# A change to a kernel

A Trainium2 kernel in raw Bass. Each change is traced through the code before it is run; then its result is given, and at the end why.

## The inputs

From the reference program:

~~~python
kernel_name = 'mk_vit_tower_d1_tok_img1024_r4_b16b6e'
~~~

The reference program's inputs, by name, type and shape:

~~~text
x: float32 [32, 3, 224, 224]
L0_tok_W: float32 [256, 588]
L0_tok_b: float32 [256]
L0_attn_wq: float32 [256, 256]
L0_attn_wk: float32 [256, 64]
L0_attn_wv: float32 [256, 64]
L0_attn_wo: float32 [256, 256]
L0_ffn_clip_x: float32 [1]
L0_ffn_clip_down: float32 [1]
L0_ffn_w_gate: float32 [704, 256]
L0_ffn_w_up: float32 [704, 256]
L0_ffn_w_down: float32 [256, 704]
~~~

## The kernel

This version passes the check below. Parts that the changes do not touch are left out, as marked.

~~~python
from contextlib import ExitStack
import numpy as np
import concourse.bass as bass
from concourse import mybir
F32 = mybir.dt.float32
BF16 = mybir.dt.bfloat16
FP16 = mybir.dt.float16
INT8 = mybir.dt.int8
ALU = mybir.AluOpType
ACT = mybir.ActivationFunctionType
AX = mybir.AxisListType
P = 128
IMAGES, CHANNELS, PATCH, GRID = 32, 3, 14, 16
TOKENS = GRID * GRID
TB = TOKENS // P
D = 256
DC = D // P
# ... lines 18 to 20 left out
HEADS, KV, HD = 16, 4, 16
GROUPS = HEADS // KV
QK = HEADS + KV
QKV_COLS = (HEADS + 2 * KV) * HD
I = 704
IM = -(-I // P)
IH = I - (IM - 1) * P
EPS = 1e-5
QMAX = 127.0
PARTS = ((0, 0), (0, 1), (1, 0))
ROUND = 1.5 * 2.0 ** 23
MASKED = -1e30
# ... lines 33 to 39 stand in the diff
GT = 512
NG = IMAGES * TOKENS // GT
GTT = GT // P
A_HALVES = ((0, 3 * GT), (3 * GT, (IM - 1) * GT + GT // 2))
A_COLS = (IM - 1) * GT + GT // 2
POOL_M = (1, 4)
DVE_M = (0, 2, 3, 5)
class Image:
    def __init__(self, pair, offset):
# ... lines 49 to 51 left out
        self.parity = offset % 2
        self.half = pair + offset // 2
    def __add__(self, k):
        return Image(self.pair, self.offset + k)
    def exists(self):
        return not self.known or 0 <= self.n < IMAGES
# ... lines 58 to 68 left out
def wait(eng, sem, value):
    if isinstance(value, int) and value <= 0:
        return
    eng.wait_ge(sem, value)
JOBS = [("patch", 0), ("out", 0), ("qkv", 0), ("qkv", 1), ("o_t", 0), ("o_t", 1)]
PLACE = {("patch", 0): 3, ("out", 0): -2, ("qkv", 0): 2, ("qkv", 1): 2, ("o_t", 0): -1, ("o_t", 1): -1}
PER_IMAGE = {"patch": 1, "qkv": 2, "o_t": 2, "out": 1}
def vit_layer(nc, x_t, w_emb, w_qkv, w_o, w_gate, w_up, w_down, clips, rope, eye, tri, out):
    with ExitStack() as ctx:
        def sem(name):
            return ctx.enter_context(nc.semaphore(name))
        def sb(name, shape, dt):
            return ctx.enter_context(nc.sbuf_tensor(name, shape, dt))
        act_all = sb("act_all", [P, NG * A_COLS], F32)
        wg_t = sb("wg_t", [P, DC, I], BF16)[:, :, :]
        wu_t = sb("wu_t", [P, DC, I], BF16)[:, :, :]
        wd_t = sb("wd_t", [P, IM, D], BF16)
        w_scale = sb("w_scale", [P, 2 * IM + DC], F32)
        down_row = sb("down_row", [P, D], F32)
        peak = sb("peak", [P, 32], F32)
        small = sb("small", [P, 18], F32)
        round_bias = small[:, 17:18]
        gate_scale = sb("gate_scale", [P, 2 * IM], F32)
        eye_k = sb("eye_k", [P, P], F32)
        eye_b = sb("eye_b", [P, P], BF16)
        ffn = sb("ffn", [P, 5120], F32)
        H_AT = NG * A_COLS - IMAGES * TB * D
        h_all = act_all[:, H_AT:NG * A_COLS]
        at = [0]
        def part(cols, dt=F32, rows=P):
            words = cols if dt == F32 else cols // 2
            view = act_all[0:rows, at[0]:at[0] + words]
            at[0] += words
            assert at[0] <= H_AT
            return view if dt == F32 else view.bitcast(dt)
        xt = [part(KC * TOKENS).rearrange("p (c t) -> p c t", c=KC) for _ in range(2)]
        x_parts = [part(2 * KC * TOKENS, FP16).rearrange("p (s c t) -> p s c t", s=2, c=KC) for _ in range(2)]
        we = part(2 * KC * D, FP16).rearrange("p (s c e) -> p s c e", s=2, c=KC)
        wqkv = part(2 * DC * QKV_COLS, FP16).rearrange("p (s c e) -> p s c e", s=2, c=DC)
        wo = part(2 * DC * D, FP16).rearrange("p (s c e) -> p s c e", s=2, c=DC)
        raw = act_all[:, NG * A_COLS - KC * D - DC * QKV_COLS - DC * D:NG * A_COLS]
        raw_we = raw[:, 0:KC * D].rearrange("p (c e) -> p c e", c=KC)
        raw_wqkv = raw[:, KC * D:KC * D + DC * QKV_COLS].rearrange("p (c e) -> p c e", c=DC)
        raw_wo = raw[:, KC * D + DC * QKV_COLS:KC * D + DC * QKV_COLS + DC * D].rearrange("p (c e) -> p c e", c=DC)
        h_parts = part(2 * TB * D, FP16).rearrange("p (s e) -> p s e", s=2)
        h_t = part(2 * DC * TOKENS, FP16).rearrange("p (s b c t) -> p s b c t", s=2, b=TB, c=DC)
        qkv = part(TB * QKV_COLS).rearrange("p (b e) -> p b e", b=TB)
        rot_a = part(TB * QK * HD).rearrange("p (b h d) -> p b h d", b=TB, h=QK)
        rot_b = part(TB * QK * HD).rearrange("p (b h d) -> p b h d", b=TB, h=QK)
        qk = part(TB * QK * HD).rearrange("p (b h d) -> p b h d", b=TB, h=QK)
# ... lines 119 to 126 stand in the diff
        diagonals = [p.rearrange("p h (a b) s -> p (h a) b s", a=2)[:, :, 0, :] for p in probs]
        o_sb = part(GROUPS * TOKENS).rearrange("p (g t) -> p g t", g=GROUPS)
        on = part(TB * D).rearrange("p (b e) -> p b e", b=TB)
        on_parts = ffn[:, 4096:4608].bitcast(FP16).rearrange("p (s e) -> p s e", s=2)
        on_t = part(2 * DC * TOKENS, FP16).rearrange("p (s b c t) -> p s b c t", s=2, b=TB, c=DC)
        h1 = [part(TB * D).rearrange("p (b e) -> p b e", b=TB) for _ in range(2)]
        eye_f = part(P)
        eye_h = part(P, FP16)
        tri_f = part(P)
        tri_b = part(P, BF16)
# ... lines 137 to 146 left out
        sums = part(TB * HEADS).rearrange("p (b h a) -> p b h a", b=TB, a=1)
        gate_n = ffn[:, 0:IM * D].rearrange("p (m e) -> p m e", m=IM)
        up_n = ffn[:, IM * D:2 * IM * D].rearrange("p (m e) -> p m e", m=IM)
        gate_q = ffn[:, 2 * IM * D:5 * IM * D // 2].bitcast(BF16).rearrange("p (m e) -> p m e", m=IM)
        up_q = ffn[:, 5 * IM * D // 2:3 * IM * D].bitcast(BF16).rearrange("p (m e) -> p m e", m=IM)
# ... lines 152 to 156 left out
        x8 = [ffn[:, 256 * k:256 * (k + 1)].bitcast(INT8) for k in range(2)]
        xq = [ffn[:, 512 + 512 * k:1024 + 512 * k].bitcast(BF16).rearrange("p (t e) -> p t e", t=GTT)
              for k in range(2)]
        xq_t = [ffn[:, 1536 + 512 * k:2048 + 512 * k].bitcast(BF16).rearrange("p (b c t) -> p b c t", b=GTT, c=DC)
                for k in range(2)]
        silu = [ffn[:, 2560 + 512 * k:3072 + 512 * k] for k in range(3)]
        up_sb = [ffn[:, 4096 + 512 * k:4608 + 512 * k] for k in range(2)]
        scaled = [ffn[:, 1024 * k:1024 * (k + 1)].rearrange("p (t e) -> p t e", t=GTT) for k in range(4)]
# ... lines 165 to 167 left out
        bank = [pair[k // 2][:, 512 * (k % 2):512 * (k % 2 + 1)] for k in range(8)]
        shared = bank[0:2]
        st_bank = bank[2:4]
        max_bank = bank[4:6]
# ... lines 172 to 177 left out
        prep = sem("prep")
        weights_quantised = sem("weights_quantised")
        weights_turned = sem("weights_turned")
        weights_ready = sem("weights_ready")
        xt_loaded = [sem("xt_loaded0"), sem("xt_loaded1")]
        weights_high = sem("weights_high")
        weights_split = sem("weights_split")
        x_high_ready = sem("x_high_ready")
        x_low_ready = sem("x_low_ready")
# ... lines 187 to 193 stand in the diff
        on_turned = [sem("on_turned0"), sem("on_turned1")]
        stats_done = sem("stats_done")
        var_ready = sem("var_ready")
        rstd_ready = sem("rstd_ready")
        h_high_ready = sem("h_high_ready")
        h_low_ready = sem("h_low_ready")
        h_turned = [sem("h_turned0"), sem("h_turned1")]
        centre_done = sem("centre_done")
        centred = sem("centred")
        v_ready = sem("v_ready")
# ... lines 204 to 210 stand in the diff
        unit_reduced = sem("unit_reduced")
        scored = sem("scored")
        exp_done = sem("exp_done")
        masked = sem("masked")
        pv_done = sem("pv_done")
        o_copied = sem("o_copied")
        sums_ready = sem("sums_ready")
        h1_stored = [sem("h1_stored0"), sem("h1_stored1")]
        stats2_done = sem("stats2_done")
# ... lines 220 to 252 left out
        def h_of(img, tb=None):
# ... lines 254 to 258 left out
        def _(sp):
            def load_x(par, n):
                sp.dma_start(xt[par], x_t[n]).then_inc(xt_loaded[par], 16)
            sp.dma_start(raw_we, w_emb).then_inc(emb_loaded, 16)
            load_x(0, 0)
            sp.dma_start(eye_f, eye).then_inc(consts_loaded, 16)
            sp.dma_start(tri_f, tri).then_inc(consts_loaded, 16)
            sp.dma_start(small[:, 0:2], clips).then_inc(consts_loaded, 16)
            sp.dma_start(raw_wqkv, w_qkv).then_inc(consts_loaded, 16)
            sp.dma_start(rope_s.rearrange("p s b h d -> p s b (h d)"), rope).then_inc(consts_loaded, 16)
            load_x(1, 1)
            sp.dma_start(raw_wo, w_o).then_inc(consts_loaded, 16)
            for natural, w in ((gate_n, w_gate), (up_n, w_up)):
                full = (IM - 1) * P
                sp.dma_start(natural[:, 0:IM - 1, :],
                             w[0:full, :].rearrange("(m p) e -> p m e", p=P)).then_inc(ffn_loaded, 16)
                for half in range(2):
                    sp.dma_start(natural[IH * half:IH * (half + 1), IM - 1, :],
                                 w[full:I, :]).then_inc(ffn_loaded, 16)
            def store_h1(n, k):
                sp.wait_ge(read["out"], n + 1)
                sp.dma_start(out_rows[:, bass.ds(n, 1)] if not isinstance(n, int) else out_rows[:, n:n + 1],
                             h1[k].rearrange("p (a t) e -> p a t e", a=1)).then_inc(h1_stored[k], 16)
            sp.dma_start(down_n, w_down.rearrange("(c p) i -> p c i", p=P)).then_inc(ffn_loaded, 16)
            def next_x(n):
                sp.wait_ge(x_high_ready, n - 1)
                sp.wait_ge(x_low_ready, n - 1)
                load_x(n % 2, n)
            def turn_h(n):
                sp.wait_ge(h_low_ready, n + 1)
                if n > 0:
# ... lines 290 to 301 stand in the diff
                sp.wait_ge(unit_reduced, (n + 1) * PAIRS_U)
                if n >= 2:
                    sp.wait_ge(scored, (n - 1) * PAIRS_S)
                for first, last, turned in ((4, 10, first_turned), (0, 4, second_turned)):
                    for tb in range(TB):
                        sp.dma_start_transpose(
                            qk_op[n % 2][:, first:last, tb * P:(tb + 1) * P],
                            stacks[n % 2][:, tb, 2 * first:2 * last, :].rearrange("p h k -> p (h k)")
                        ).then_inc(turned[n % 2], 16)
            def turn_on(n):
                sp.wait_ge(on_low_ready, n + 1)
                if n > 0:
                    sp.wait_ge(done["out"], n)
                sp.dma_start_transpose(on_t.rearrange("p s b c t -> p (s b c) t"),
                                       on_parts.rearrange("p s e -> p (s e)")).then_inc(on_turned[n % 2], 16)
            def step(x):
                early, late = x + 1, x + -1
                if (x + 5).exists():
                    next_x(x.n + 5)
                if (x + 3).exists():
                    turn_h(early.n + 2)
# ... lines 323 to 329 stand in the diff
                    store_h1(late.n - 1, (late.n - 1) % 2)
            for n in range(FIRST_STEP, IMAGES + 3):
                step(Image(0, n))
            for k in range(2):
                sp.wait_ge(h1_stored[k], 8 * IMAGES)
            def turn_x(g, k):
                if g == 0:
                    sp.wait_ge(xq_first_ready, 1)
                else:
                    sp.wait_ge(xq_ready, g)
                if g >= 2:
                    sp.wait_ge(up_done, (g - 1) * IM)
                sp.dma_start_transpose(xq_t[k].rearrange("p b c t -> p (b c) t"),
# ... lines 343 to 345 left out
            for k in range(2):
                sp.wait_ge(xq_turned[k], 8 * NG)
            for slot in range(4):
                sp.wait_ge(y_added[slot], 16 * (NG // 4))
        @block.tensor
        def _(pe):
            def take_bank(img, job):
                at = JOBS.index(job)
                x, back = img + -PLACE[job], 2
                while back < 4 * len(JOBS):
                    turn, place = divmod(at - back, len(JOBS))
                    kind, nth = JOBS[place]
                    last = x + (PLACE[JOBS[place]] + turn)
                    if last.exists():
                        wait(pe, read[kind], last.n * PER_IMAGE[kind] + (nth + 1))
# ... lines 361 to 363 left out
            def patch(x, tb):
# ... lines 365 to 373 left out
                xs = x_parts[z.parity]
                for c in range(KC):
                    k = P if c < KC - 1 else K_LAST
                    for sx, sw in PARTS:
                        mm = pe.matmul(b, xs[0:k, sx, c, tb * P:(tb + 1) * P], we[0:k, sw, c, :],
                                       start=(c == 0 and (sx, sw) == PARTS[0]),
                                       stop=(c == KC - 1 and (sx, sw) == PARTS[-1]))
                if tb == TB - 1:
                    mm.then_inc(done["patch"], 1)
            def project(x, tb):
                z = x + 2
                b = take_bank(z, ("qkv", tb))
                pe.wait_ge(h_turned[z.parity], z.half * 16 + 16)
                if x.known and z.n == 0 and tb == 0:
                    pe.wait_ge(weights_split, 3)
                for c in range(DC):
                    for sx, sw in PARTS:
                        mm = pe.matmul(b[:, 0:QKV_COLS], h_t[:, sx, tb, c, :], wqkv[:, sw, c, :],
                                       start=(c == 0 and (sx, sw) == PARTS[0]),
                                       stop=(c == DC - 1 and (sx, sw) == PARTS[-1]))
                mm.then_inc(done["qkv"], 1)
            def unit_pair(x, p):
                y = x + 1
# ... lines 397 to 428 stand in the diff
            def score_pair(x, i):
                if i == 0:
                    pe.wait_ge(first_turned[x.parity], x.half * 32 + 32)
                if i == PAIRS_S // 2:
                    pe.wait_ge(second_turned[x.parity], x.half * 32 + 32)
                wait(pe, exp_done, x.n * PAIRS_S + i)
                op, k, pair_ = qk_op[x.parity], 8 + i % 2, (i + PAIRS_S // 2) % PAIRS_S
                halves = (slice(0, 64), slice(64, 128))
                for rows, b in zip(halves, st_bank):
                    pe.matmul(b[:, 0:TOKENS], op[rows, k, 0:P], op[rows, pair_, :], start=True, stop=True)
                for rows, b in zip(halves, st_bank):
                    mm = pe.matmul(b[:, TOKENS:3 * P], op[rows, k, P:TOKENS], op[rows, pair_, P:TOKENS],
                                   start=True, stop=True)
                mm.then_inc(scored, 1)
            def attend(x, half):
                pe.wait_ge(masked, x.n * 8 + (4 * half + 4))
                if half == 0:
                    pe.wait_ge(v_ready, x.n + 1)
                wait(pe, o_copied, x.n * 2 + (half - 1))
                b = o_bank[half]
                v = v_aug[x.parity]
                p = probs[half].rearrange("p (g h) k s -> p g h k s", g=2)
                for kv in range(KV):
                    pe.matmul(b[32 * kv:32 * kv + 32, :].rearrange("p (g t) -> p g t", g=2), v[:, 0, kv, :],
                              p[:, :, kv, 0:2, :].rearrange("p g k s -> p g (k s)"), start=True, stop=False,
                              skip_group_check=True)
                for kv in range(KV):
                    mm = pe.matmul(b[32 * kv:32 * kv + 32, :].rearrange("p (g t) -> p g t", g=2)[:, :, P:TOKENS],
                                   v[:, 1, kv, :], p[:, :, kv, 2, :], start=False, stop=True,
                                   skip_group_check=True)
                mm.then_inc(pv_done, 1)
            def o_turn(x, tb):
# ... lines 461 to 464 left out
                for g in range(GROUPS):
                    mm = pe.transpose(b[:, g * P:(g + 1) * P], o_sb[:, g, tb * P:(tb + 1) * P], eye_f)
                mm.then_inc(done["o_t"], 1)
            def out_project(x):
                w = x + -1
                b = take_bank(w, ("out", 0))
                pe.wait_ge(on_turned[w.parity], w.half * 16 + 16)
                for tb in range(TB):
                    for c in range(DC):
                        for sx, sw in PARTS:
                            mm = pe.matmul(b[:, tb * D:(tb + 1) * D], on_t[:, sx, tb, c, :],
                                           wo[:, sw, c, :], start=(c == 0 and (sx, sw) == PARTS[0]),
                                           stop=(c == DC - 1 and (sx, sw) == PARTS[-1]))
                mm.then_inc(done["out"], 1)
            def turn_weights(k):
                pe.wait_ge(weights_quantised, k + 1)
                if k < 2:
                    for c in range(DC):
                        for m in range(IM):
                            rows = P if m < IM - 1 else IH
                            mm = pe.transpose(bank[2 + 2 * k + c][:, m * 64:m * 64 + rows // 2].bitcast(BF16),
                                              (gate_q, up_q)[k][0:rows, m, c * P:(c + 1) * P],
                                              eye_b[0:rows, 0:rows])
                else:
                    for m in range(IM):
                        for c in range(DC):
                            at_ = ((m % 4) * DC + c) * 64
                            b = bank[6 + m // 4]
                            if m < IM - 1:
                                pe.transpose(b[:, at_:at_ + 64].bitcast(BF16), down_q[:, c, m * P:(m + 1) * P],
                                             eye_b[:, :])
                            else:
                                for half in range(2):
                                    pe.transpose(b[IH * half:IH * half + IH, at_:at_ + 64].bitcast(BF16),
                                                 down_q[:, c, m * P:I], eye_b[:, :])
                    for c in range(DC):
                        mm = pe.matmul(bank[7][:, D + c * P:D + (c + 1) * P], ones, down_diag[:, c, :],
                                       start=True, stop=True, skip_group_check=True)
                mm.then_inc(weights_turned, 1)
            def centre_weights():
                pe.wait_ge(consts_ready, 1)
                for c in range(DC):
                    mm = pe.matmul(bank[2][:, 0:QKV_COLS], ones, raw_wqkv[:, c, :], start=(c == 0),
                                   stop=(c == DC - 1))
                mm.then_inc(centre_done, 1)
# ... lines 510 to 562 left out
            def spread_peak(col):
                pe.matmul(bank[1][:, 0:P], small[:, col:col + 1].to_broadcast([P, P]), eye_k[:, :],
                          start=True, stop=True, skip_group_check=True).then_inc(peak_spread, 1)
            pe.wait_ge(scales, 1)
            spread_peak(4)
            def gate_up(half, k):
                g = 2 * half + k
                pe.wait_ge(xq_turned[k], 16 * half + 16)
                xs = xq_t[k]
                for m in range(IM):
                    slot = m % 3
                    for b, w, signal in ((bank[2 + slot], wg_t, gate_done), (bank[5 + slot], wu_t, up_done)):
                        if signal is gate_done:
                            wait(pe, silu_ready, g * IM + (m - 2))
                        elif m in POOL_M:
                            wait(pe, up_copied, g * len(POOL_M) + POOL_M.index(m))
                        else:
                            wait(pe, act_ready, g * len(DVE_M) + (DVE_M.index(m) - 1))
                        if m < IM - 1:
                            for c in range(DC):
                                mm = pe.matmul(b[:, :], w[:, c, m * P:(m + 1) * P], xs[:, :, c, :],
                                               start=(c == 0), stop=(c == DC - 1))
                        else:
                            for half_ in range(2):
                                for c in range(DC):
                                    mm = pe.matmul(b[IH * half_:IH * (half_ + 1), 0:GT // 2], w[:, c, m * P:I],
                                                   xs[:, half_ * (GTT // 2):(half_ + 1) * (GTT // 2), c, :],
                                                   start=(c == 0), stop=(c == DC - 1))
                        mm.then_inc(signal, 1)
# ... lines 592 to 602 left out
            def down(g, k):
                if not isinstance(g, int) or g >= 2:
                    pe.wait_ge(down_scaled, g - 1)
                for m in range(IM):
                    if m % 3 == 0:
                        pe.wait_ge(aq_ready, g * 2 + (m // 3 + 1))
                    for t in range(GTT):
# ... lines 610 to 613 left out
                        else:
                            rows, o = slice(IH * (t // 2), IH * (t // 2) + IH), m * GT + (t % 2) * P
                            lhs, rhs = aq[k][rows, o:o + P], wd_t[rows, m, :]
                        mm = pe.matmul(b, lhs, rhs, start=(m == 0 and t % 2 == 0), stop=(m == IM - 1),
                                       skip_group_check=True)
                mm.then_inc(down_done, 1)
# ... lines 620 to 625 left out
        def _(act):
            def embedded(x):
# ... lines 628 to 630 left out
                act.activation(h_of(z), shared[JOBS.index(("patch", 0)) % 2][:, :],
                               ACT.Copy, scale=1.0 / W_UNIT).then_inc(read["patch"], 1)
                wait(act, h_turned[z.parity - 1], (z + -1).half * 16 + 16)
                act.wait_ge(read["patch"], z.n + 1)
                fence(act)
                act.activation(h_parts[:, 0], h_of(z), ACT.Copy).then_inc(h_high_ready, 1)
            def x_high(x):
# ... lines 638 to 640 left out
                act.wait_ge(xt_loaded[v.parity], v.half * 16 + 16)
                wait(act, done["patch"], v.n - 1)
                act.activation(x_parts[v.parity][:, 0], xt[v.parity], ACT.Copy).then_inc(x_high_ready, 1)
            def projected(x, tb):
                z = x + 2
                act.wait_ge(done["qkv"], z.n * 2 + (tb + 1))
                if tb == 0:
                    act.wait_ge(rstd_ready, z.n + 1)
                    wait(act, rot_a_ready, z.n)
                    wait(act, rot_b_ready, z.n)
                    wait(act, v_ready, z.n)
                act.activation(qkv[:, tb, :], shared[JOBS.index(("qkv", tb)) % 2][:, 0:QKV_COLS],
                               ACT.Copy, scale=rstd[:, tb:tb + 1]).then_inc(read["qkv"], 1)
            def values(x):
                y = x + 1
                act.wait_ge(read["qkv"], y.n * 2 + 2)
                wait(act, pv_done, y.n * 2 - 2)
# ... lines 658 to 675 stand in the diff
            def exp_pair(x, i):
                act.wait_ge(scored, x.n * PAIRS_S + (i + 1))
                if i % 4 == 0:
                    wait(act, pv_done, x.n * 2 + (i // 4 - 1))
                o = 2 * (i % 4)
                act.activation(probs[i // 4][:, o:o + 2, 0:3, :].rearrange("p h k s -> p h (k s)"),
                               pair[1][:, :].rearrange("p (h c) -> p h c", h=2)[:, :, 0:3 * P],
                               ACT.Exp, scale=SCALE).then_inc(exp_done, 1)
            def o_copy(img, b):
                act.wait_ge(pv_done, img.n * 2 + (b + 1))
                if b == 0:
                    wait(act, done["o_t"], img.n * 2)
                act.activation(o_sb[:, 2 - 2 * b:4 - 2 * b, :].rearrange("p g t -> p (g t)"), o_bank[b][:, :],
                               ACT.Copy).then_inc(o_copied, 1)
            def on_high(x):
                w = x + -1
                act.wait_ge(read["o_t"], w.n * 2 + 2)
                wait(act, on_turned[w.parity - 1], (w + -1).half * 16 + 16)
                act.activation(on_parts[:, 0], on.rearrange("p b e -> p (b e)"), ACT.Copy).then_inc(on_high_ready, 1)
            def normalise2(x):
                w = x + -3
                act.wait_ge(shift2_ready, w.n + 1)
                for tb in range(TB):
                    act.activation(h_of(w, tb), h1[w.parity][:, tb, :], ACT.Identity, bias=shift2[:, tb:tb + 1],
                                   scale=rstd2s[:, tb:tb + 1]).then_inc(xn2_ready, 1)
            def weights_turned_copy():
                for k, t in enumerate((wg_t, wu_t)):
                    act.wait_ge(weights_turned, k + 1)
                    for c in range(DC):
                        op = act.activation(t[:, c, :], bank[2 + 2 * k + c][:, 0:I // 2].bitcast(BF16), ACT.Copy)
                op.then_inc(weights_ready, 1)
            act.wait_ge(emb_loaded, 16)
            act.activation(we[:, 0], raw_we, ACT.Copy, scale=W_UNIT).then_inc(weights_high, 1)
            act.wait_ge(xt_loaded[0], 16)
            act.activation(x_parts[0][:, 0], xt[0], ACT.Copy).then_inc(x_high_ready, 1)
            act.wait_ge(consts_loaded, CONSTS)
            act.wait_ge(centred, 1)
            act.activation(wqkv[:, 0], raw_wqkv, ACT.Copy, scale=W_UNIT).then_inc(weights_high, 1)
            act.activation(wo[:, 0], raw_wo, ACT.Copy, scale=W_UNIT).then_inc(weights_high, 1)
            act.activation(small[:, 2:4], small[:, 0:2], ACT.Exp, scale=-1.0).then_inc(sig_ready, 1)
            act.wait_ge(consts_ready, 1)
            def step(x):
# ... lines 718 to 726 left out
                if (x + 1).exists():
                    projected(late, 0)
                    projected(late, 1)
                if (x + -1).exists():
                    exp_pair(late, 2)
                    exp_pair(late, 3)
                if (x + 4).exists():
                    x_high(early)
                if (x + -2).exists():
# ... lines 736 to 743 stand in the diff
                    fill_stack(late)
                if (x + 3).exists():
                    embedded(early)
                if (x + -1).exists():
                    exp_pair(late, 6)
                    o_copy(late, 0)
                    exp_pair(late, 7)
                if (x + -3).exists():
                    normalise2(x)
# ... lines 753 to 756 left out
            def widen_first():
                act.wait_ge(x_first_quantised, 1)
                act.activation(xq[0].rearrange("p t e -> p (t e)"), x8[0], ACT.Copy).then_inc(xq_first_ready, 1)
            def copy_up(g, m):
                j = POOL_M.index(m)
                act.wait_ge(up_done, g * IM + (m + 1))
                wait(act, act_by_pool, g * len(POOL_M) + (j - 1))
                act.activation(up_sb[j], bank[5 + m % 3][:, :], ACT.Copy, scale=gate_scale[:, IM + m:IM + m + 1]
                               ).then_inc(up_copied, 1)
            def pass_b(half, k):
                g = 2 * half + k
                for m in range(IM):
                    cols = GT if m < IM - 1 else GT // 2
                    act.wait_ge(gate_done, g * IM + (m + 1))
                    if m in POOL_M:
                        wait(act, act_by_pool, g * len(POOL_M) + POOL_M.index(m))
                    else:
                        wait(act, act_ready, g * len(DVE_M) + (DVE_M.index(m) - 1))
                    act.activation(silu[m % 3][:, 0:cols], bank[2 + m % 3][:, 0:cols], ACT.Silu,
                                   scale=gate_scale[:, m:m + 1]).then_inc(silu_ready, 1)
# ... lines 777 to 785 left out
            def widen(g, k):
                for half, (lo, hi) in enumerate(A_HALVES):
                    if isinstance(g, int) and g == 0:
                        act.wait_ge(a_quantised, 2)
                    else:
                        act.wait_ge(a_quantised, g * 2 + (half + 1))
                    if half == 0 and (not isinstance(g, int) or g >= 2):
                        act.wait_ge(down_done, g - 1)
                    act.activation(aq[k][:, lo:hi], q8[k][:, lo:hi], ACT.Copy).then_inc(aq_ready, 1)
# ... lines 795 to 800 left out
        def _(pool):
# ... lines 802 to 807 left out
            def rotate(x):
                z = x + 2
                pool.wait_ge(read["qkv"], z.n * 2 + 2)
                wait(pool, qk_ready, z.n)
                pool.tensor_tensor(rot_a, qk_of_qkv, rope_s[:, 0].to_broadcast([P, TB, QK, HD]),
                                   ALU.mult).then_inc(rot_a_ready, 1)
            def rotate_cross(x):
                z = x + 2
                pool.wait_ge(read["qkv"], z.n * 2 + 2)
                wait(pool, qk_ready, z.n)
                for half in range(2):
                    to = slice(8 * half, 8 * half + 8)
                    of = slice(8 - 8 * half, 16 - 8 * half)
                    op = pool.tensor_tensor(rot_b[:, :, :, to], qk_of_qkv[:, :, :, of],
                                            rope_s[:, 1, :, :, to].to_broadcast([P, TB, QK, 8]), ALU.mult)
                op.then_inc(rot_b_ready, 1)
            def flat(t):
# ... lines 825 to 831 stand in the diff
                pool.wait_ge(rot_a_ready, z.n + 1)
                pool.tensor_tensor(flat(qk), flat(rot_a), flat(rot_b), ALU.add).then_inc(qk_ready, 1)
            def x_low(v):
                if v.known and v.n == 0:
                    return
                pool.wait_ge(x_high_ready, v.n + 1)
                pool.tensor_tensor(x_parts[v.parity][:, 1], xt[v.parity], x_parts[v.parity][:, 0],
                                   ALU.subtract).then_inc(x_low_ready, 1)
            def power(ready, n, to, of, signal, rows=None):
                pool.wait_ge(ready, n + 1)
                if rows is not None:
                    wait(pool, rows, n * 2)
# ... lines 844 to 911 left out
        def _(dve):
            steps = [0]
            def link(op):
                steps[0] += 1
                op.then_inc(prep, 1)
                dve.wait_ge(prep, steps[0])
            def weights_low(nth, parts, raw_):
                dve.wait_ge(weights_high, nth)
                flat_ = "p c e -> p (c e)"
                dve.scalar_tensor_tensor(parts[:, 1].rearrange(flat_), raw_.rearrange(flat_), W_UNIT,
                                         parts[:, 0].rearrange(flat_), ALU.mult, ALU.subtract).then_inc(
                                             weights_split, 1)
            dve.memset(ones, 1.0)
            dve.memset(neg_half, -0.5)
            dve.memset(round_bias, ROUND)
# ... lines 927 to 939 stand in the diff
            weights_low(1, we, raw_we)
            dve.wait_ge(x_high_ready, 1)
            dve.tensor_tensor(x_parts[0][:, 1], xt[0], x_parts[0][:, 0], ALU.subtract).then_inc(x_low_ready, 1)
            dve.wait_ge(consts_loaded, CONSTS)
            dve.tensor_copy(eye_b[:, :], eye_f)
            dve.tensor_copy(eye_k[:, :], eye_f)
            dve.tensor_copy(eye_h, eye_f)
            link(dve.tensor_copy(tri_b, tri_f))
            dve.engine_nop().then_inc(consts_ready, 1)
            dve.wait_ge(centre_done, 1)
            for c in range(DC):
                op = dve.scalar_tensor_tensor(raw_wqkv[:, c, :], bank[2][:, 0:QKV_COLS], -1.0 / D, raw_wqkv[:, c, :],
                                              ALU.mult, ALU.add)
            op.then_inc(centred, 1)
            weights_low(2, wqkv, raw_wqkv)
            weights_low(3, wo, raw_wo)
            dve.wait_ge(sig_ready, 1)
            link(dve.tensor_scalar(small[:, 6:8], small[:, 2:4], 1.0, QMAX, ALU.add, ALU.mult))
            link(dve.reciprocal(small[:, 10:12], small[:, 6:8]))
            FFN = ((gate_n, gate_q, IM), (up_n, up_q, IM), (down_n, down_q, DC))
            def quantise_weights(k):
                natural, q, tiles = FFN[k]
                dve.wait_ge(ffn_loaded, FFN_WEIGHTS)
                of = slice(IM * k, IM * k + tiles)
                link(dve.tensor_reduce(w_scale[:, of], natural, AX.X, ALU.max, apply_absolute_value=True))
                link(dve.tensor_scalar(w_scale[:, of], w_scale[:, of], 1.0 / QMAX, None, ALU.mult))
                link(dve.reciprocal(w_inv[:, of], w_scale[:, of]))
# ... lines 967 to 969 left out
                link(op)
                link(dve.tensor_scalar(q, natural, ROUND, QMAX, ALU.subtract, ALU.min))
                if k < 2:
                    dve.engine_nop().then_inc(weights_quantised, 1)
                else:
                    for c in range(DC):
                        op = dve.tensor_scalar(down_diag[:, c, :], eye_f, w_scale[:, 2 * IM + c:2 * IM + c + 1],
                                               None, ALU.mult)
                    op.then_inc(weights_quantised, 1)
            def low(x):
                z = x + 2
                stack = stacks[z.parity]
                dve.wait_ge(stack_filled, z.n + 1)
                fence(dve)
                dve.tensor_tensor(stack[:, :, 0:HEADS, 32:48], qk[:, :, 0:HEADS, :],
                                  stack[:, :, 0:HEADS, 16:32], ALU.subtract)
                dve.tensor_tensor(stack[:, :, HEADS:QK, 0:16], qk[:, :, HEADS:QK, :],
                                  stack[:, :, HEADS:QK, 16:32], ALU.subtract).then_inc(low_ready, 1)
            def reduce_pair(x, p):
                y = x + 1
                to = stacks[y.parity][:, min(p // 2, 1), 0:HEADS, 48].rearrange("p (g k) -> p k g", g=GROUPS)
                to = to[:, 2 * (p % 2):2 * (p % 2) + 2, :]
                n_ = GROUPS
                if p >= 2:
                    to, n_ = to[:, :, 2 * (p // 2 - 1):2 * (p // 2 - 1) + 2], 2
                dve.wait_ge(unit_scored, y.n * PAIRS_U + (p + 1))
                dve.tensor_reduce(to, pair[2][:, :].rearrange("p (k g t) -> p k g t", k=2, g=n_), AX.X,
# ... lines 997 to 1018 left out
            def norm_var(x):
                z = x + 2
                dve.wait_ge(stats_done, z.n * 5 + 4)
                wait(dve, rstd_ready, z.n)
                dve.tensor_scalar(var, mv[:, :, 1], EPS, W_UNIT * W_UNIT, ALU.add, ALU.mult).then_inc(var_ready, 1)
                dve.engine_nop().then_inc(stats_done, 1)
            def o_sums(x):
                w = x + -1
                dve.wait_ge(done["o_t"], w.n * 2 + 2)
                o = pair[0][:, :].rearrange("p (b h d) -> p b h d", b=TB, h=HEADS)
                dve.reciprocal(sums, o[:, :, :, HD:HD + 1]).then_inc(sums_ready, 1)
            def o_normalise(x):
                w = x + -1
                o = pair[0][:, :].rearrange("p (h d) -> p h d", h=TB * HEADS)
                dve.wait_ge(sums_ready, w.n + 1)
                wait(dve, on_high_ready, w.n)
                wait(dve, on_low_ready, w.n)
                dve.tensor_tensor(on.rearrange("p b (h d) -> p (b h) d", h=HEADS), o[:, :, 0:HD],
                                  sums.rearrange("p b h a -> p (b h) a").to_broadcast([P, TB * HEADS, HD]),
                                  ALU.mult).then_inc(read["o_t"], 2)
            def residual(x):
                w = x + -1
                wait(dve, h1_stored[w.parity], w.half * 16)
                wait(dve, xn2_ready, w.n * 2 - 2)
                dve.wait_ge(done["out"], w.n + 1)
                fence(dve)
                dve.scalar_tensor_tensor(h1[w.parity].rearrange("p b e -> p (b e)"),
# ... lines 1046 to 1052 left out
            def norm2_stats(x):
# ... lines 1054 to 1056 left out
                for tb in range(TB):
                    dve.bn_stats(stats2[:, tb, :], h1[w.parity][:, tb, :]).then_inc(stats2_done, 1)
# ... lines 1059 to 1069 left out
            def shift2_of(x):
                w = x + -1
                dve.wait_ge(rstd2_ready, w.n + 1)
                wait(dve, xn2_ready, w.n * 2)
# ... lines 1074 to 1135 left out
            link(dve.tensor_reduce(small[:, 5:6], bank[1][:, 0:P], AX.X, ALU.max))
            link(dve.tensor_scalar(small[:, 6:7], small[:, 5:6], small[:, 10:11], None, ALU.mult))
            link(dve.reciprocal(small[:, 7:8], small[:, 6:7]))
# ... lines 1139 to 1173 left out
            link(dve.engine_nop())
            link(dve.tensor_reduce(small[:, 8:9], peak[:, 0:2 * NG], AX.X, ALU.max))
            dve.engine_nop().then_inc(act_peak, 1)
            dve.wait_ge(peak_spread, 2)
            link(dve.tensor_reduce(small[:, 9:10], bank[1][:, 0:P], AX.X, ALU.max))
            link(dve.tensor_scalar(small[:, 12:13], small[:, 9:10], small[:, 11:12], None, ALU.mult))
            link(dve.reciprocal(small[:, 13:14], small[:, 12:13]))
            dve.engine_nop().then_inc(down_scale_ready, 1)
            def quantise(g, k, half):
                lo, hi = A_HALVES[half]
                if half == 0 and (not isinstance(g, int) or g >= 2):
# ... lines 1185 to 1187 left out
            def scale_down(g, k, slot):
                dve.wait_ge(down_done, g + 1)
                dve.tensor_tensor(scaled[slot], pair[k][:, :].rearrange("p (a e) -> p a e", a=GTT),
                                  down_row[:, :].rearrange("p (a e) -> p a e", a=1).to_broadcast([P, GTT, D]),
                                  ALU.mult).then_inc(down_scaled, 1)
            def pass_c(turn, slot, ahead=True):
                g, k = 4 * turn + slot, slot % 2
                if ahead:
                    quantise(g + 2, k, 0)
                if not isinstance(turn, int) or turn >= 1:
                    dve.wait_ge(y_added[slot], turn * 16)
# ... lines 1199 to 1204 left out
            link(dve.tensor_scalar(down_row[:, :], down_row[:, :], small[:, 12:13], None, ALU.mult))
# ... lines 1206 to 1212 left out
def kernel(**inputs):
# ... lines 1214 to 1218 left out
    px = px.reshape(IMAGES, K_PATCH, TOKENS)
    pad = KC * P - K_PATCH - 1
    px = np.concatenate([px, np.ones((IMAGES, 1, TOKENS), x.dtype), np.zeros((IMAGES, pad, TOKENS), x.dtype)], 1)
    px = px.reshape(IMAGES, KC, P, TOKENS).transpose(0, 2, 1, 3)
# ... lines 1223 to 1227 left out
    half = HD // 2
    freq = (np.float32(1.0) / np.float32(10000.0) ** (np.arange(half, dtype=np.float32) / np.float32(half)))
    ang = np.arange(TOKENS, dtype=np.float32)[:, None] * freq.astype(np.float32)[None, :]
# ... lines 1231 to 1244 left out
    args.append(nc.dram_tensor("out", (IMAGES, TOKENS, D), F32, kind="ExternalOutput").ap())
# ... lines 1246 to 1248 left out
~~~

## The check

Each version is built for the chip and then run in the instruction-level simulator with its race detector on. The run must end, and the outputs must be finite and agree with the reference within bounds. A version can fail by a data race, a semaphore race, a deadlock, NaN or inf, wrong values, a read of memory that it has not written, or a refusal by the build. The simulator fills memory that was never written with NaN and refuses most reads of bytes that still belong to an earlier tile. The race detector takes semaphore waits and drains, with what follows from them, as order. Queue order serves between TensorE's matmuls and transposes, except in the row-tile case below; on another engine it does not order a compute instruction's write after an earlier compute instruction's read, whatever the distance. It also counts as data races, when nothing orders them, two engines on one PSUM bank and 32-partition quadrant, reads included; two matmuls from different row tiles of one tiling mode into one bank and quadrant; and two Pool instructions in which different Q7 cores both read or both write the same 16 partitions, the cores being counted from each operand's start partition. A wait on an engine's compute instruction covers its earlier compute instructions. Most reads of SBUF or PSUM bytes last written under another tensor's name are refused, padding included.

## Change 1, to the kernel above

~~~diff
--- before.py
+++ after.py
@@ -33,7 +33,7 @@
 FAR = 60000.0
 W_UNIT = 64.0
 M_UNIT = 64.0
-MAX_SCALE = 1.0 / 8.0
+MAX_SCALE = 1.0 / 64.0
 SCALE = HD ** -0.5
 PAIRS_U = 6
 PAIRS_S = HEADS // 2
@@ -119,8 +119,10 @@
         qk_of_qkv = qkv[:, :, 0:QK * HD].rearrange("p b (h d) -> p b h d", h=QK)
         rope_s = part(2 * TB * HD).rearrange("p (s b h d) -> p s b h d", s=2, b=TB, h=1)
         stacks = [part(TB * QK * 64, FP16).rearrange("p (b h k) -> p b h k", b=TB, h=QK) for _ in range(2)]
-        max_stack = part(TB * QK * 32, FP16).rearrange("p (b h k) -> p b h k", b=TB, h=QK)
-        max_op = part(5 * TOKENS, FP16).rearrange("p (b g t) -> p b g t", b=TB, g=5)
+        key_stack = part(TB * KV * 64, FP16).rearrange("p (b h k) -> p b h k", b=TB, h=KV)
+        max_q = part(8 * TOKENS, FP16).rearrange("p (b g t) -> p b g t", b=TB, g=8)
+        max_k = [ffn[:, 4608 + 256 * k:4864 + 256 * k].bitcast(FP16).rearrange("p (b g t) -> p b g t", b=TB, g=2)
+                 for k in range(2)]
         qk_op = [part(10 * TOKENS, FP16).rearrange("p (g t) -> p g t", g=10) for _ in range(2)]
         v_aug = [part(TB * KV * 32).rearrange("p (b h d) -> p b h d", b=TB, h=KV) for _ in range(2)]
         probs = [t.rearrange("p (h k s) -> p h k s", h=8, k=4) for t in (part(8 * 4 * P), ffn[:, 0:8 * 4 * P])]
@@ -187,7 +189,8 @@
         on_high_ready = sem("on_high_ready")
         done = {k: sem(f"{k}_done") for k in PER_IMAGE}
         read = {k: sem(f"{k}_read") for k in PER_IMAGE}
-        max_turned = [sem("max_turned0"), sem("max_turned1")]
+        max_first_turned = [sem("max_first_turned0"), sem("max_first_turned1")]
+        max_second_turned = [sem("max_second_turned0"), sem("max_second_turned1")]
         first_turned = [sem("first_turned0"), sem("first_turned1")]
         second_turned = [sem("second_turned0"), sem("second_turned1")]
         on_low_ready = sem("on_low_ready")
@@ -204,7 +207,7 @@
         rot_a_ready = sem("rot_a_ready")
         rot_b_ready = sem("rot_b_ready")
         qk_ready = sem("qk_ready")
-        high_ready = sem("high_ready")
+        key_ready = sem("key_ready")
         low_ready = sem("low_ready")
         stack_filled = sem("stack_filled")
         unit_scored = sem("unit_scored")
@@ -290,12 +293,23 @@
                     sp.wait_ge(done["qkv"], n * 2)
                 sp.dma_start_transpose(h_t.rearrange("p s b c t -> p (s b c) t"),
                                        h_parts.rearrange("p s e -> p (s e)")).then_inc(h_turned[n % 2], 16)
-            def turn_max(n):
-                sp.wait_ge(high_ready, n + 1)
+            def turn_queries(n, tb, turned):
+                sp.dma_start_transpose(max_q[:, tb], stacks[n % 2][:, tb, 0:HEADS, :].rearrange("p h k -> p (h k)")
+                                       ).then_inc(turned[n % 2], 16)
+            def turn_max_first(n):
+                sp.wait_ge(key_ready, n + 1)
+                sp.wait_ge(stack_filled, n + 1)
+                sp.wait_ge(low_ready, n + 1)
+                if n > 0:
+                    sp.wait_ge(unit_scored, (n - 1) * PAIRS_U + 2)
+                sp.dma_start_transpose(max_k[n % 2].rearrange("p b g t -> p (b g) t"),
+                                       key_stack.rearrange("p b h k -> p (b h k)")).then_inc(
+                                           max_first_turned[n % 2], 16)
+                turn_queries(n, 0, max_first_turned)
+            def turn_max_second(n):
                 if n > 0:
                     sp.wait_ge(unit_scored, n * PAIRS_U)
-                sp.dma_start_transpose(max_op.rearrange("p b g t -> p (b g) t"),
-                                       max_stack.rearrange("p b h k -> p (b h k)")).then_inc(max_turned[n % 2], 16)
+                turn_queries(n, 1, max_second_turned)
             def turn_stack(n):
                 sp.wait_ge(stack_filled, n + 1)
                 sp.wait_ge(low_ready, n + 1)
@@ -323,7 +337,8 @@
                 if (x + -1).exists():
                     turn_on(x.n - 1)
                 if (x + 2).exists():
-                    turn_max(x.n + 2)
+                    turn_max_first(x.n + 2)
+                    turn_max_second(x.n + 2)
                 if (x + 1).exists():
                     turn_stack(x.n + 1)
                 if (x + -2).exists():
@@ -397,32 +412,31 @@
                 if x.known and y.n == 0 and p == 0:
                     pe.wait_ge(weights_ready, 2)
                 if p == 0:
-                    pe.wait_ge(max_turned[y.parity], y.half * 16 + 16)
+                    pe.wait_ge(max_first_turned[y.parity], y.half * 32 + 32)
+                if p == 2:
+                    pe.wait_ge(max_second_turned[y.parity], y.half * 16 + 16)
                 wait(pe, unit_reduced, y.n * PAIRS_U + p)
+                keys, halves = max_k[y.parity], (slice(0, 64), slice(64, 128))
                 if p < 2:
                     for g in range(GROUPS):
-                        for j in range(2):
-                            kv = 2 * p + j
-                            rows = slice(32 * kv, 32 * kv + 32)
-                            pe.matmul(max_bank[j][:, g * P:(g + 1) * P], max_op[rows, 0, g, :],
-                                      max_op[rows, 0, 4, :], start=(g == 0), stop=False, skip_group_check=True)
+                        for rows, b in zip(halves, max_bank):
+                            pe.matmul(b[:, g * P:(g + 1) * P], max_q[rows, 0, 2 * g + p, :], keys[rows, 0, p, :],
+                                      start=(g == 0), stop=False, skip_group_check=True)
                 else:
                     for g in range(2):
-                        for j in range(2):
-                            kv = 2 * (p % 2) + j
-                            rows = slice(32 * kv, 32 * kv + 32)
-                            pe.matmul(max_bank[j][:, g * TOKENS:(g + 1) * TOKENS].rearrange("p (b t) -> p b t", b=TB),
-                                      max_op[rows, 1, 2 * (p // 2 - 1) + g, :], max_op[rows, :, 4, :], start=(g == 0),
-                                      stop=False, skip_group_check=True)
-                halves = (slice(0, 64), slice(64, 128)) if p % 2 == 0 else (slice(64, 128), slice(0, 64))
-                for j in range(2):
-                    for t in halves:
+                        for rows, b in zip(halves, max_bank):
+                            pe.matmul(b[:, g * TOKENS:(g + 1) * TOKENS].rearrange("p (b t) -> p b t", b=TB),
+                                      max_q[rows, 1, 2 * (2 * (p // 2 - 1) + g) + p % 2, :], keys[rows, :, p % 2, :],
+                                      start=(g == 0), stop=False, skip_group_check=True)
+                for turn in range(2):
+                    for j in range(2):
+                        t = halves[(j + turn) % 2]
                         if p < 2:
-                            on_diagonal = max_bank[j][t, :].rearrange("p (g t) -> p g t", g=GROUPS)[:, :, t]
+                            on_diagonal = max_bank[j].rearrange("p (g t) -> p g t", g=GROUPS)[:, :, t]
                         else:
-                            on_diagonal = max_bank[j][t, :].rearrange("p (g b t) -> p g b t", g=2, b=TB)[:, :, 1, t]
+                            on_diagonal = max_bank[j].rearrange("p (g b t) -> p g b t", g=2, b=TB)[:, :, 1, t]
                         n_ = GROUPS if p < 2 else 2
-                        mm = pe.matmul(on_diagonal, eye_b[t, t],
+                        mm = pe.matmul(on_diagonal, eye_b[t, :],
                                        tri_b[t, t].rearrange("p (a t) -> p a t", a=1).to_broadcast([64, n_, 64]),
                                        start=False, stop=True, skip_group_check=True)
                 mm.then_inc(unit_scored, 1)
@@ -658,18 +672,15 @@
                 act.activation(v_aug[y.parity][:, :, :, 0:HD],
                                qkv[:, :, QK * HD:QKV_COLS].rearrange("p b (h d) -> p b h d", h=KV),
                                ACT.Copy).then_inc(v_ready, 1)
-            def high(x):
-                z = x + 2
-                act.wait_ge(qk_ready, z.n + 1)
-                wait(act, max_turned[z.parity - 1], (z + -1).half * 16 + 16)
-                act.activation(max_stack[:, :, :, 0:16], qk[:, :, :, :], ACT.Copy, scale=MAX_SCALE).then_inc(
-                    high_ready, 1)
             def fill_stack(x):
                 z = x + 2
                 stack = stacks[z.parity]
                 act.wait_ge(qk_ready, z.n + 1)
                 wait(act, first_turned[z.parity], z.half * 32)
                 wait(act, second_turned[z.parity], z.half * 32)
+                wait(act, max_first_turned[z.parity - 1], (z + -1).half * 32 + 32)
+                act.activation(key_stack[:, :, :, 16:32], qk[:, :, HEADS:QK, :], ACT.Copy, scale=MAX_SCALE).then_inc(
+                    key_ready, 1)
                 act.activation(stack[:, :, :, 16:32], qk[:, :, :, :], ACT.Copy)
                 act.activation(stack[:, :, 0:HEADS, 0:16], qk[:, :, 0:HEADS, :], ACT.Copy)
                 act.activation(stack[:, :, HEADS:QK, 32:48], qk[:, :, HEADS:QK, :], ACT.Copy).then_inc(stack_filled, 1)
@@ -736,8 +747,6 @@
                     on_high(late)
                 if (x + -1).exists():
                     exp_pair(late, 4)
-                if (x + 1).exists():
-                    high(late)
                 if (x + -1).exists():
                     exp_pair(late, 5)
                 if (x + 1).exists():
@@ -825,7 +834,7 @@
                 return t.rearrange("p b h d -> p (b h d)")
             def add_rotated(x):
                 z = x + 2
-                wait(pool, high_ready, z.n)
+                wait(pool, key_ready, z.n)
                 wait(pool, stack_filled, z.n)
                 wait(pool, low_ready, z.n)
                 pool.wait_ge(rot_b_ready, z.n + 1)
@@ -927,13 +936,14 @@
             for k in range(2):
                 link(dve.memset(stacks[k].rearrange("p b h k -> p (b h k)"), 0.0))
                 dve.memset(stacks[k][:, :, HEADS:QK, 48:49], -M_UNIT)
-            link(dve.memset(max_stack.rearrange("p b h k -> p (b h k)"), 0.0))
+            link(dve.memset(key_stack.rearrange("p b h k -> p (b h k)"), 0.0))
             for block_ in range(TOKENS // 64):
-                at_ = max_stack[64 * (block_ % 2):64 * (block_ % 2) + 64, block_ // 2]
+                rows, tb = slice(64 * (block_ % 2), 64 * (block_ % 2) + 64), block_ // 2
                 if block_ < 3:
-                    dve.memset(at_[:, 0:HEADS, 16 + 5 * block_:21 + 5 * block_], -FAR)
+                    for k in range(2):
+                        dve.memset(stacks[k][rows, tb, 0:HEADS, 49 + 5 * block_:54 + 5 * block_], -FAR)
                 if block_ > 0:
-                    dve.memset(at_[:, HEADS:QK, 16:16 + 5 * block_], FAR)
+                    dve.memset(key_stack[rows, tb, :, 49:49 + 5 * block_], FAR)
             for k in range(2):
                 link(dve.memset(v_aug[k].rearrange("p b h d -> p (b h d)"), 0.0))
                 link(dve.memset(v_aug[k][:, :, :, HD:HD + 1], 1.0))
~~~

### Trace

1. The diff in order.
 - `MAX_SCALE` goes from 1/8 to 1/64.
 - `max_stack` and `max_op` become `key_stack`, `max_q` (8 groups per block) and `max_k[2]`, the last in `ffn[:, 4608:5120]`.
 - `max_turned` becomes `max_first_turned` and `max_second_turned`; `high_ready` becomes `key_ready`.
 - SP: `turn_max` becomes `turn_max_first` and `turn_max_second`, which transpose from `stacks`.
 - PE: `unit_pair` goes from 32-row to 64-row operands, and the diagonal mask matmuls change shape and order.
 - ACT: `high` is removed; `fill_stack` writes `key_stack`.
 - Pool: `add_rotated` waits on `key_ready`.
 - DVE: the mask memsets move to columns 49 to 63 of `stacks` and `key_stack`.

2. Scale. Before, both sides were multiplied by 1/8, a product of 1/64. Now only the key carries 1/64, and the product is unchanged. Query columns 0:16 and 32:48 meet `key_stack` columns memset to 0, so only the high-by-high product in 16:32 counts. Column 48 (the old maximum) meets 0. Query columns 49:64 hold -FAR in `stacks`; the stack's own key rows there stay 0 from the memset, so `score_pair` is not disturbed. The last mask slice is 49+10 to 64, inside the 64 columns.

3. Space. `max_k[k]` is 256 words, or 512 fp16, equal to 2·2·128. `on_parts` ends at 4608 and `probs[1]` at 4096, so neither overlaps it. `gate_q` and `up_q` end at 3·6·256 = 4608. Where `down_n`, `down_q`, `down_diag` and `ones` lie is left out. In `act_all`, `max_stack` took 640 words and `max_op` 640; `key_stack` takes 2·4·64/2 = 256 and `max_q` 8·256/2 = 1024. The sum is 1280 both times, with no growth.

4. First fill. Does ACT or a DMA meet bytes not yet set? The zero memsets are linked, and the -FAR and FAR memsets come before a later `link(...)` on `v_aug`, whose wait covers earlier DVE work. `consts_ready` is raised after that, and ACT waits for it before its steps. `turn_max_first` waits `key_ready`, so the DMA follows the memsets too. Closed.

5. Can the query transposes race with writes into `stacks`? For n, `turn_max_first` waits `stack_filled` and `low_ready` at n+1, covering ACT and DVE writers. `reduce_pair` writes column 48 of block 0 for p = 0, 1, after `unit_scored`, which follows PE's wait for `max_first_turned` at half·32+32. Block 1 is written for p ≥ 2, after PE's wait at p = 2 for `max_second_turned`. So each half is read before its column is written.

6. May `fill_stack` for z overwrite a stack still being read by the second query transpose of z-2? It waits `first_turned[z.parity]` at `z.half * 32`. Those DMAs were issued after `unit_reduced` reached (z-1)·6, so PE had passed p = 2 of image z-2, where it waited on that transpose. `key_stack` is covered by the wait on `max_first_turned[z.parity - 1]` at `(z + -1).half * 32 + 32`; z = 0 gives 0 and is skipped, z = 1 gives 32, z = 31 gives 15·32+32 = 512, which is 16 images of 32 each.

7. Reuse of the transposed operands. For n = 1, block 0 of `max_q` is rewritten after `unit_scored` ≥ 2, so pairs 0 and 1 of image 0 have read it. Block 1 is rewritten after `unit_scored` ≥ 6. `max_k[n % 2]` was last read by image n-2, whose six pairs are below (n-1)·6+2. Two DMAs share `max_first_turned[k]`, but PE waits for the full 32 and the next use of that parity follows those matmuls, so no wait is met by a mixture.

8. Deadlock. In SP step x, `turn_max_first(x+2)` now also waits for `low_ready` of image x+2 before `turn_stack(x+1)` is issued. `fill_stack` runs in ACT's step x+1, behind `exp_pair` of image x, which needs `turn_stack(x)` from SP step x-1. The scores that need `turn_stack(x+1)` belong to the next step. No cycle shows in the printed lines; the place of `low` in DVE's step is left out.

9. PE, score matmuls of `unit_pair`. `for rows, b in zip(halves, max_bank)` gives rows 0:64 to `max_bank[0]` and rows 64:128 to `max_bank[1]`, all 128 output partitions. Both are K = 64, M = 128, with row tiles at 0 and 64. So far each row tile keeps its own bank.

10. PE, diagonal matmuls. With `t = halves[(j + turn) % 2]` the order is:
 - turn 0, j 0: rows 0:64 into `max_bank[0]`
 - turn 0, j 1: rows 64:128 into `max_bank[1]`
 - turn 1, j 0: rows 64:128 into `max_bank[0]`
 - turn 1, j 1: rows 0:64 into `max_bank[1]`

 The stationary operand is `eye_b[t, :]`, 64 rows by 128 columns, so every output covers all 128 partitions. The values are right: rows of the output outside t receive zeros.

11. Is anything between the two row tiles on one bank? In turn 1, rows 64:128 write all four quadrants of `max_bank[0]`, which rows 0:64 wrote both in the scores and in turn 0. The mode is the same, K = 64 and M = 128. No semaphore or drain stands between; the only signal is `mm.then_inc(unit_scored, 1)` after the last. The columns overlap too: the turn 1 diagonal accumulates onto addresses the score matmuls of the other row tile wrote.

12. Does queue order settle it? The Trainium skill's PSUM page says different row tiles may not access one PSUM bank at the same time, that software must synchronise them, and that two such writes into one bank and quadrant raise a collision. The check likewise excepts row tiles from queue order. The alternation makes concurrent neighbours use different banks, but gives no order between turn 0 j 0 and turn 1 j 0.

13. Was the old form subject to this? It wrote `max_bank[j][t, :]` with `eye_b[t, t]`: rows 0:64 into partitions 0:64 and rows 64:128 into partitions 64:128, so different quadrants. Its scores used 32-row operands, another tiling mode. `score_pair` also keeps each half in its own bank. The change removes that separation.

14. Weighing. The SP, ACT, DVE and Pool rewiring holds. The crossed row tiles on each of the two banks occur in every pair from p = 0 of image 0, on every schedule, with no wait. The forecast is a data race on PSUM.

Verdict before the run: it fails with a data race (chance of passing: 10 in 100).

### Result

The version failed with a data race.

~~~text
PsumBankConflict: PSUM bank conflict (core 0): PE WRITE(pair2) and the earlier PE WRITE(pair2) both use PSUM bank 4, partitions 0-31, and nothing orders them: the earlier instruction is PE instruction #153 and engine PE is only synchronized with PE instructions through #114. PSUM collision: two Tensor Engine matmuls from different row tiles (stationary operands at SBUF partitions 0 and 64, tiling mode 64x128) write the same PSUM bank quadrant (partitions 0-127 and 0-127) without ordering. The PE array runs different row tiles of one tiling mode concurrently; on trn2 this is NRT error 1004 (PSUM_COLLISION) at 4 or more fp32 columns per matmul and silently wrong sums at 1-2 columns.
Prior Instruction I-1147 :  PE Matmult out=[dt.float32@pair2_set:[[1024, 128], [128, 4], [1, 64]]] in=[dt.bfloat16@act_all_set+51712:[[90112, 64], [0, 4], [1, 64]], dt.bfloat16@eye_b_set:[[128, 64], [1, 128]]] start_tensor_calc=False stop_tensor_calc=True tile_size=(64, 128) tile_position=(0, 0) 
Current Instruction I-1149 :  PE Matmult out=[dt.float32@pair2_set+64:[[1024, 128], [128, 4], [1, 64]]] in=[dt.bfloat16@act_all_set+5818944:[[90112, 64], [0, 4], [1, 64]], dt.bfloat16@eye_b_set+8192:[[128, 64], [1, 128]]] start_tensor_calc=False stop_tensor_calc=True tile_size=(64, 128) tile_position=(64, 0) 
~~~

## Why change 1 failed

Another version passed the same check. Against the failing version:

~~~diff
--- before.py
+++ after.py
@@ -90,7 +90,8 @@
         round_bias = small[:, 17:18]
         gate_scale = sb("gate_scale", [P, 2 * IM], F32)
         eye_k = sb("eye_k", [P, P], F32)
-        eye_b = sb("eye_b", [P, P], BF16)
+        eye_wide = sb("eye_wide", [P, P + 64], BF16)
+        eye_b = eye_wide[:, 0:P]
         ffn = sb("ffn", [P, 5120], F32)
         H_AT = NG * A_COLS - IMAGES * TB * D
         h_all = act_all[:, H_AT:NG * A_COLS]
@@ -428,16 +429,17 @@
                             pe.matmul(b[:, g * TOKENS:(g + 1) * TOKENS].rearrange("p (b t) -> p b t", b=TB),
                                       max_q[rows, 1, 2 * (2 * (p // 2 - 1) + g) + p % 2, :], keys[rows, :, p % 2, :],
                                       start=(g == 0), stop=False, skip_group_check=True)
-                for turn in range(2):
-                    for j in range(2):
-                        t = halves[(j + turn) % 2]
+                for t in range(2):
+                    for j, rows in enumerate(halves):
+                        block_ = slice(64 * t, 64 * t + 64)
                         if p < 2:
-                            on_diagonal = max_bank[j].rearrange("p (g t) -> p g t", g=GROUPS)[:, :, t]
+                            on_diagonal = max_bank[j].rearrange("p (g t) -> p g t", g=GROUPS)[:, :, block_]
                         else:
-                            on_diagonal = max_bank[j].rearrange("p (g b t) -> p g b t", g=2, b=TB)[:, :, 1, t]
+                            on_diagonal = max_bank[j].rearrange("p (g b t) -> p g b t", g=2, b=TB)[:, :, 1, block_]
                         n_ = GROUPS if p < 2 else 2
-                        mm = pe.matmul(on_diagonal, eye_b[t, :],
-                                       tri_b[t, t].rearrange("p (a t) -> p a t", a=1).to_broadcast([64, n_, 64]),
+                        at_ = 64 * ((t + j) % 2)
+                        mm = pe.matmul(on_diagonal, eye_wide[rows, at_:at_ + P],
+                                       tri_b[rows, rows].rearrange("p (a t) -> p a t", a=1).to_broadcast([64, n_, 64]),
                                        start=False, stop=True, skip_group_check=True)
                 mm.then_inc(unit_scored, 1)
             def score_pair(x, i):
@@ -951,7 +953,8 @@
             dve.wait_ge(x_high_ready, 1)
             dve.tensor_tensor(x_parts[0][:, 1], xt[0], x_parts[0][:, 0], ALU.subtract).then_inc(x_low_ready, 1)
             dve.wait_ge(consts_loaded, CONSTS)
-            dve.tensor_copy(eye_b[:, :], eye_f)
+            dve.tensor_copy(eye_b, eye_f)
+            dve.tensor_copy(eye_wide[:, P:P + 64], eye_f[:, 0:64])
             dve.tensor_copy(eye_k[:, :], eye_f)
             dve.tensor_copy(eye_h, eye_f)
             link(dve.tensor_copy(tri_b, tri_f))
~~~

The fault lies in `t = halves[(j + turn) % 2]` together with `eye_b[t, :]`. At turn 0, j 0, SBUF rows 0:64 feed `max_bank[0]`, which is PSUM bank 4. At turn 1, j 0, rows 64:128 feed the same bank. The stationary operand is 128 columns wide, so both matmuls write partitions 0-127.

The message names this pair. I-1147 is at position (0, 0) with output offset 0. I-1149 is at (64, 0) with output offset +64. Both have tile size (64, 128). Nothing orders them, because `unit_scored` rises only after the last matmul.

The deciding rule comes from the message, the stated check and the PSUM page alike: queue order does not cover different row tiles of one tiling mode on one bank and quadrant. The columns written by this pair are disjoint, which does not help.

The earlier kernel used `max_bank[j][t, :]` with `eye_b[t, t]`, so the two row halves wrote different partition halves, hence different quadrants.

The repair ties `rows` to `j` and moves the identity through `eye_wide[rows, at_:at_ + P]`, with 64 further columns filled by DVE. Each bank then receives one row tile within the pair. This cures the fault.

The hazard is real on trn2: each matmul of this pair writes 4·64 = 256 columns, and for such writes the PSUM page measures error 1004 at four or more. Whether these two would overlap in time was not run on a chip.

The trace in hindsight. The cause was also right. Steps 10 to 12 decided it: step 10 listed the four diagonal matmuls, step 11 found rows 64:128 meeting rows 0:64 on `max_bank[0]`, and step 12 applied the row-tile exception. The message's pair is exactly turn 0, j 0 and turn 1, j 0.



Steps 3 and 8 left doubts on omitted lines: the place of `down_n` and its neighbours, and the place of `low` in the DVE step. The passing version's diff leaves the `ffn` placement of `max_k` and the SP order unchanged, so the simulator meets neither an overlap nor a deadlock there; on a chip both are not run.

To carry over. When matmuls that use part of the array's rows are widened to all 128 output partitions, list the row tile, bank and quadrants of each in issue order, and check that no two row tiles of one tiling mode write one bank quadrant without a wait that covers the earlier matmul, or an explicit drain, between them.
